# A change to a kernel

A Trainium2 kernel in raw Bass. Each change is traced through the code before it is run; then its result is given, and at the end why.

## The inputs

From the reference program:

~~~python
kernel_name = 'mk_flamingo_gated_d1_seqx_r4_1cbab5'
~~~

The reference program's inputs, by name, type and shape:

~~~text
x: float32 [2, 1024, 256]
ctx_1024: float32 [2, 64, 256]
g_xattn: float32 [1]
g_ffn: float32 [1]
L0_xattn_Wq: float32 [256, 1024]
L0_xattn_Wk: float32 [256, 1024]
L0_xattn_Wv: float32 [256, 1024]
L0_xattn_Wo: float32 [1024, 256]
L0_xattn_bo: float32 [256]
L0_ffn_gate_w: float32 [256, 8]
L0_ffn_w1: float32 [8, 256, 1024]
L0_ffn_b1: float32 [8, 1024]
L0_ffn_w2: float32 [8, 1024, 256]
L0_ffn_b2: float32 [8, 256]
~~~

## The kernel

This version passes the check below. Parts that the changes do not touch are left out, as marked.

~~~python
import concourse.bass as bass
from concourse import mybir
from contextlib import ExitStack
def gated_cross_attention_moe_kernel(nc, x, ctx_tokens, g_xattn, g_ffn, Wq, Wk, Wv, Wo, bo,
                                     gate_w, w1, b1, w2, b2, out):
    f32 = mybir.dt.float32
    f32r = mybir.dt.float32r
    u32 = mybir.dt.uint32
    i32 = mybir.dt.int32
    ALU = mybir.AluOpType
    ACT = mybir.ActivationFunctionType
    AX = mybir.AxisListType.X
    ds = bass.ds
    P = 128
    B, S, D = x.shape
    M = ctx_tokens.shape[1]
    HD = Wq.shape[1]
    DH = 64
    H = HD // DH
    E, _, F = w1.shape
    TOP = 2
    NT = B * S // P
    TB = S // P
    KD = D // P
    NP = HD // P
    NF = F // P
    HM = H * M
    CH = 512
    NCH = S // CH
    BANK = 512
    NQ = B * TOP
    SCALE = DH ** -0.5
    EPS = 1e-5
    LEAD, LAG = 2, 3
    assert 2 * DH == P and 2 * M == P and B * M == P and TOP == 2 and NCH == 2 and KD == 2
    xf = x.rearrange("b s d -> (b s) d")
    cursor = [(nc.sbuf_base + 63) // 64 * 64]
    def place(name, shape, dtype=f32, at=None):
        size = 4
        for n in shape[1:]:
            size *= n
        offset = cursor[0] if at is None else at[0]
        t = nc.alloc_sbuf_tensor_at(name, shape, dtype, offset=offset)
        (cursor if at is None else at)[0] = offset + (size + 31) // 32 * 32
        return t
    xt = place("xt", [P, NT, D])
    yT_hi = place("yT_hi", [P, KD, NT * P], f32r)
    yT_lo = place("yT_lo", [P, KD, NT * P], f32r)
    ident = place("ident", [P, P])
    gate_sb = place("gate_sb", [P, KD, E])
    stats1 = place("stats1", [P, NT, 6])
# ... lines 52 to 57 left out
    dm = place("dm", [P, TB])
    nu = place("nu", [P, TB])
    half_bits = place("half_bits", [P, TB], i32)
    gg = place("gg", [P, 2])
    tg = place("tg", [P, 2])
    mx = place("mx", [P, 2, H])
    sm = place("sm", [P, 2, H])
# ... lines 65 to 71 left out
    ones_row = place("ones_row", [1, P])
# ... lines 73 to 76 left out
    bo_row = place("bo_row", [1, D])
# ... lines 78 to 85 left out
    wqT = place("wqT", [P, NP, D], at=first)
    kbd = place("kbd", [P, NP, B, P], at=first)
    vbd = place("vbd", [P, NP, B, P], at=first)
    ctx_sb = place("ctx_sb", [P, D], at=first)
    ctxT = place("ctxT", [P, KD, P], at=first)
# ... lines 91 to 125 left out
    def as_f32(ap):
        return ap.bitcast(f32)
    stack = ExitStack()
    with stack:
        ps = stack.enter_context(nc.psum_tensor("ps", [P, 8, BANK], f32))
        def sem(name):
            return stack.enter_context(nc.semaphore(name))
        ld_ctx, ld_wk, ld_wq, ld_wv, ld_wo = (sem("ld_" + n) for n in ("ctx", "wk", "wq", "wv", "wo"))
        ld_x = [sem(f"ld_x_{b}") for b in range(B)]
        ld_small, ld_b12 = sem("ld_small"), sem("ld_b12")
        ident_ready, zeros_ready, rows_ready = sem("ident_ready"), sem("zeros_ready"), sem("rows_ready")
        tanh_done, tgbo_ready = sem("tanh_done"), sem("tgbo_ready")
        grp_done, grp_act, grp_dve = sem("grp_done"), sem("grp_act"), sem("grp_dve")
        grp_hi = sem("grp_hi")
        stats_done, ln_step = sem("stats_done"), sem("ln_step")
# ... lines 141 to 158 left out
        FREE_BANKS, FREE_GELS, FREE_SPLITS = 2, 2, 4
        PIECES0 = 4
        Y1_FROM = 5
        MEANS_AT, LOGITS_AT, PROBS_AT, SHARES_AT, SELECT_AT = 8, 10, 11, 12, 14
        PIECES = [0, 0, 0, 0, 2, 1, 1, 1, 1, 2, 2, 1, 2, 1, 2, 0]
        assert sum(PIECES) == len(PIECES) == NCH * NF
        def y1_tiles(n):
            return range(TB + 2 * (n - Y1_FROM), TB + 2 * (n - Y1_FROM) + 2) if Y1_FROM <= n < Y1_FROM + TB // 2 else ()
# ... lines 167 to 173 left out
        FINISH_AT = (1, 1)
        def back_pair(c, f):
            return {(0, 1): 0, (0, 2): 1, (0, 3): 2, (0, 4): 3, (1, 3): 4, (1, 4): 5}.get((c, f))
        def sum_is_through(eng, b, c):
            eng.wait_ge(w2_done, ((b * TOP + TOP - 1) * NCH + c + 1) * NF + FREE_SPLITS)
            if b > 0:
                eng.wait_ge(oTT_done, (b - 1) * (TB // 2) + (c + 1) * (TB // 2 // NCH))
        def over_chunks(eng, q, body):
            if q in (0, NQ - 1):
                for c in range(NCH):
# ... lines 184 to 192 left out
        number = {g: n for n, g in enumerate(groups)}
        EARLY = number[("vT", 0)]
        GRP_BANK = {g: n % 8 if n < EARLY else 4 + (n - EARLY) % 3 for n, g in enumerate(groups)}
        GRP_BEFORE = {g: next((h for h in reversed(groups[:n]) if GRP_BANK[h] == GRP_BANK[g]), None)
                      for n, g in enumerate(groups)}
        reader = {}
        counts = {"act": 0, "dve": 0}
        for kind, i in groups:
            who = "act" if kind in ("kT", "wqT", "vT") and i % 2 == 0 else "dve"
            counts[who] += 1
            reader[(kind, i)] = (who, counts[who])
        def wait_group_read(eng, kind, i):
            who, n = reader[(kind, i)]
            eng.wait_ge(grp_act if who == "act" else grp_dve, n)
        LOGITS = [0, 6]
        STEPS = list(range(-LEAD, NT + LAG))
        Y_FROM = TB + LAG + 1
        ROUTE_AT = Y_FROM + TB // 2
        LOOP0, LOOP1 = LAG + 1, Y_FROM
        assert (LOOP1 - LOOP0) % 2 == 0 and ROUTE_AT == NT
        def run_steps(eng, step, value_groups=lambda: None, norm_begins=lambda: None, route=lambda: None,
                      before_last=lambda s: None):
            for s in STEPS:
                if s == 1:
                    value_groups()
                if s < LOOP0:
                    step(s, s % 2)
            with eng.Fori(0, (LOOP1 - LOOP0) // 2) as i:
                step(LOOP0 + i * 2, 0)
                step(LOOP0 + 1 + i * 2, 1)
            for s in STEPS:
                if s >= LOOP1:
                    if s == Y_FROM:
                        norm_begins()
                    if s == ROUTE_AT:
                        route()
                    if s > ROUTE_AT:
                        before_last(s)
                    step(s, s % 2)
        def norm_tiles(s):
            return range(2 * (s - Y_FROM), 2 * (s - Y_FROM) + 2) if isinstance(s, int) and Y_FROM <= s < ROUTE_AT else ()
        def active(t):
            return not isinstance(t, int) or 0 <= t < NT
        def wait_pos(eng, s, v):
            if not isinstance(v, int) or v > 0:
                eng.wait_ge(s, v)
        block = stack.enter_context(nc.Block())
        @block.sync
        def _(sp):
            def load_x(b):
                sp.dma_start(xt[:, b * TB:(b + 1) * TB, :],
                             xf[b * S:(b + 1) * S, :].rearrange("(t p) d -> p t d", p=P)).then_inc(ld_x[b], 16)
            sp.dma_start(ctx_sb[:, :], ctx_tokens.rearrange("b m d -> (b m) d")).then_inc(ld_ctx, 16)
            sp.dma_start(wk_sb[:, :, :], Wk.rearrange("(k p) n -> p k n", p=P)).then_inc(ld_wk, 16)
            sp.dma_start(wq_sb[:, :, :], Wq.rearrange("(k p) n -> p k n", p=P)).then_inc(ld_wq, 16)
            load_x(0)
            sp.dma_start(wv_sb[:, :, :], Wv.rearrange("(k p) n -> p k n", p=P)).then_inc(ld_wv, 16)
            sp.dma_start(wo_sb[:, :, :], Wo.rearrange("(k p) n -> p k n", p=P)).then_inc(ld_wo, 16)
            load_x(1)
            sp.wait_ge(grp_done, len(groups))
            sp.dma_start(b1_sb[:, :], b1).then_inc(ld_b12, 16)
            sp.dma_start(b2_sb[:, :], b2).then_inc(ld_b12, 16)
            for q in range(NQ):
                b, slot = q // TOP, q % TOP
                if q < TOP:
                    sp.wait_ge(*((x1_done, 1) if slot == 0 else (out_done, NT)))
                else:
                    sp.wait_ge(w_lo_done, PIECES0 + 2 * NCH * NF * (q - TOP))
                sp.wait_ge(idx_ready, b + 1)
                e = sp.value_load(idx[0:1, b, slot:slot + 1], min_val=0, max_val=E - 1)
                sp.dma_start(stage_w1[slot][:, :, :],
                             w1[ds(e, 1), :, :].rearrange("o (k p) n -> p (o k) n", p=P)).then_inc(staged_w1[slot], 16)
                sp.dma_start(stage_w2[slot][:, :, :],
                             w2[ds(e, 1), :, :].rearrange("o (k p) n -> p (o k) n", p=P)).then_inc(staged_w2[slot], 16)
            with sp.Fori(0, NT // 2) as i:
                sp.wait_ge(x2_done, i + 1)
                sp.dma_start(out[ds(i * 2 * P, 2 * P), :].rearrange("(t p) d -> p t d", p=P),
                             xt[:, ds(i * 2, 2), :]).then_inc(stored, 16)
            sp.wait_ge(stored, 16 * (NT // 2))
        @block.gpsimd
        def _(pool):
            nc.gpsimd.memset(ident[:, :], 0.0).then_inc(zeros_ready, 1)
            pool.wait_ge(zeros_ready, 1)
            nc.gpsimd.affine_select(out=ident[:, :], in_=ident[:, :], compare_op=ALU.not_equal, fill=1.0,
                                    base=0, pattern=[[-1, P]], channel_multiplier=1).then_inc(ident_ready, 1)
            nc.gpsimd.memset(kbd[:, :, :, :], 0.0).then_inc(zeros_ready, 1)
            nc.gpsimd.memset(vbd[:, :, :, :], 0.0).then_inc(zeros_ready, 1)
            nc.gpsimd.memset(ones_row[:, :], 1.0)
            for e in range(E):
                last = nc.gpsimd.memset(iota_row[:, e:e + 1], float(e))
            last.then_inc(rows_ready, 1)
            def step(s, par):
                t = s - 1
                if active(t):
                    q = (par - 1) % 2
                    pool.wait_ge(recip_done, t + 1)
                    pr = sx[:, q, :].rearrange("p (h m) -> p h m", m=M)
                    nc.gpsimd.tensor_tensor(pr, pr, rs[:, q, :].unsqueeze(2).broadcast_to([P, H, M]),
                                            ALU.mult).then_inc(mul_done, 1)
                t = s + LEAD
                if active(t):
                    wait_pos(pool, xT_done, t - 1)
                    tile = xt[:, ds(t, 1), :].rearrange("p o d -> p (o d)")
                    nc.gpsimd.tensor_tensor(xn[:, par, :], tile, mean1[:, ds(t, 1)].broadcast_to([P, D]),
                                            ALU.subtract).then_inc(xc_ready, 1)
                    pool.wait_ge(xc_ready, t + 1)
                    nc.gpsimd.tensor_tensor(xn[:, par, :], xn[:, par, :], rstd1[:, ds(t, 1)].broadcast_to([P, D]),
                                            ALU.mult).then_inc(xn_ready, 1)
            pool.wait_ge(ln_ready, 1)
            run_steps(pool, step)
            pool.wait_ge(ln_ready, 3)
            for t in range(TB, NT):
                pool.wait_ge(yT_done, t - 1)
                nc.gpsimd.tensor_tensor(yb[:, t % 2, :], xt[:, t, :], mean2[:, t:t + 1].broadcast_to([P, D]),
                                        ALU.subtract).then_inc(xc_ready, 1)
                pool.wait_ge(xc_ready, NT + t - TB + 1)
                nc.gpsimd.tensor_tensor(yb[:, t % 2, :], yb[:, t % 2, :], rstd2[:, t:t + 1].broadcast_to([P, D]),
                                        ALU.mult).then_inc(y_ready, 1)
        @block.scalar
        def _(act):
            act.dma_start(gg[:, 0:1], g_xattn.rearrange("(o n) -> o n", o=1).broadcast_to([P, 1])).then_inc(ld_small, 16)
            act.dma_start(gg[:, 1:2], g_ffn.rearrange("(o n) -> o n", o=1).broadcast_to([P, 1])).then_inc(ld_small, 16)
            act.dma_start(bo_row[:, :], bo.rearrange("(o n) -> o n", o=1)).then_inc(ld_small, 16)
            act.dma_start(gate_sb[:, :, :], gate_w.rearrange("(k p) e -> p k e", p=P)).then_inc(ld_small, 16)
            def y_high(t, bank, c0, until):
                act.wait_ge(yT_done, until)
                for k in range(KD):
                    last = nc.scalar.activation(yT_hi[:, k, t * P:(t + 1) * P],
                                                ps[:, bank, c0 + k * P:c0 + (k + 1) * P],
                                                ACT.Copy, accum_out=ysum[:, k, t:t + 1])
                last.then_inc(yhi_ready, 1)
            def route(b):
                act.wait_ge(route_sub, b + 1)
                nc.scalar.activation(row[:, 2, :], row[:, 1, :], ACT.Exp).then_inc(route_exp, 1)
            act.wait_ge(rows_ready, 1)
            nc.scalar.activation(warm[:, 0:1], ones_row[:, 0:1], ACT.Exp)
            def group(kind, i):
                n = number[(kind, i)]
                bank = ps[:, GRP_BANK[(kind, i)], :]
                if kind in ("kT", "vT") and i % 2 == 0:
                    act.wait_ge(grp_done, n + 1)
                    act.wait_ge(zeros_ready, 3)
                    dst = kbd if kind == "kT" else vbd
                    for h in range(2):
                        r = slice(h * DH, (h + 1) * DH)
                        last = nc.scalar.activation(
                            dst[r, 4 * i:4 * i + 4, :, h * M:(h + 1) * M],
                            bank[r, :].rearrange("p (m b j) -> p m b j", m=4, b=B), ACT.Copy,
                            scale=SCALE if kind == "kT" else 1.0)
                    last.then_inc(grp_act, 1)
                if kind == "wqT" and i % 2 == 0:
                    act.wait_ge(grp_done, n + 1)
                    nc.scalar.activation(wqT[:, 2 * i:2 * i + 2, :],
                                         bank.rearrange("p (m c) -> p m c", m=2), ACT.Copy).then_inc(grp_act, 1)
                if kind == "A":
                    act.wait_ge(grp_done, n + 1)
                    ct, mp = i // 4, i % 4
                    dst = a_hi[:, ct, :].rearrange("p (b m x) -> p m b x", b=B, x=P)[:, 2 * mp:2 * mp + 2, :, :]
                    nc.scalar.activation(dst, bank.rearrange("p (m b x) -> p m b x", m=2, b=B),
                                         ACT.Copy).then_inc(grp_hi, 1)
                if kind == "VW":
                    act.wait_ge(grp_done, n + 1)
                    nc.scalar.activation(vw[:, 2 * i:2 * i + 2, 0:D], bank.rearrange("p (m n) -> p m n", m=2),
                                         ACT.Copy, scale=tg[:, 0:1]).then_inc(grp_hi, 1)
            for g in groups[:EARLY]:
                group(*g)
            act.wait_ge(ld_small, 64)
            nc.scalar.activation(tg[:, :], gg[:, :], ACT.Tanh).then_inc(tanh_done, 1)
            def value_groups():
                act.wait_ge(tanh_done, 1)
                for g in groups[EARLY:]:
                    group(*g)
            def step(s, par):
                t = s - 2
                if active(t):
                    for half in range(2):
                        act.wait_ge(pT_done, 2 * t + half + 1)
                        if half == 0:
                            wait_pos(act, out_done, t - 1)
                        nc.scalar.activation(pT_hi[:, par, 4 * half:4 * half + 4, :],
                                             ps[:, 4 + half, :].rearrange("p (m i) -> p m i", m=4),
                                             ACT.Copy).then_inc(phi_ready, 1)
                t = s - 1
                if active(t):
                    q = (par - 1) % 2
                    act.wait_ge(sub_done, t + 1)
                    nc.scalar.activation(sx[:, q, 0:BANK], sx[:, q, 0:BANK], ACT.Exp).then_inc(exp_done, 1)
                for y in norm_tiles(s):
                    y_high(y, 7, y % 2 * D, norm_tiles(s)[-1] + 1)
                t = s + 1
                if active(t):
                    q = (par + 1) % 2
                    act.wait_ge(xT_done, t + 1)
                    wait_pos(act, scores_done, t - 1)
                    nc.scalar.activation(xT_hi[:, q, :, :], ps[:, 7, 0:D].rearrange("p (k i) -> p k i", k=KD),
                                         ACT.Copy).then_inc(xhi_ready, 1)
                t = s
                if active(t):
                    act.wait_ge(max_done, t + 1)
                    wait_pos(act, pT_done, 2 * (t - 1))
                    for h in range(H // 2, H):
                        c0 = h * M
                        last = nc.scalar.activation(sx[:, par, c0:c0 + M], ps[:, 2 * par + 1, c0 - BANK:c0 - BANK + M],
                                                    ACT.Exp, bias=mx[:, par, h:h + 1],
                                                    accum_out=sm[:, par, h:h + 1])
                    last.then_inc(head_done, 1)
            def before_last(s):
                if s == ROUTE_AT + 1:
                    nc.scalar.activation(warm[:, 1:2], ones_row[:, 0:1], ACT.Gelu)
# ... lines 402 to 412 left out
            def finish(b, c):
                sum_is_through(act, b, c)
                nc.scalar.activation(oT[:, 0, c * CH:(c + 1) * CH], ps[:, 2 * c, :], ACT.Identity,
                                     bias=b2sel[:, b, 0:1]).then_inc(oT0_ready, 1)
# ... lines 417 to 452 left out
        def _(dve):
            ln = [0]
            def link(ins):
                ln[0] += 1
                ins.then_inc(ln_step, 1)
                dve.wait_ge(ln_step, ln[0])
# ... lines 459 to 475 left out
                        link(stt(nu[:, :], ve[:, :], -0.5, r, ALU.mult, ALU.mult))
                        link(tt(nu[:, :], nu[:, :], r, ALU.mult))
                        link(stt(r, nu[:, :], 1.5, r, ALU.add, ALU.mult))
            def x_stats(b):
                dve.wait_ge(ld_x[b], 16)
                with dve.Fori(0, TB // 4) as i:
                    for j in range(4):
                        t = i * 4 + (b * TB + j)
                        nc.vector.bn_stats(stats1[:, ds(t, 1), :].rearrange("p o s -> p (o s)"),
                                           xt[:, ds(t, 1), :].rearrange("p o d -> p (o d)")).then_inc(stats_done, 1)
            def x_norm(b, parts=range(4)):
                if 0 in parts:
                    dve.wait_ge(stats_done, (b + 1) * TB)
                norm(b, mean1, rstd1, parts)
                if 3 in parts:
                    dve.sem_inc(ln_ready, 1)
            def group(kind, i):
                n = number[(kind, i)]
                bank = ps[:, GRP_BANK[(kind, i)], :]
                if kind == "ctxT":
                    dve.wait_ge(grp_done, n + 1)
                    nc.vector.tensor_copy(ctxT[:, :, :], bank[:, 0:D].rearrange("p (k i) -> p k i", k=KD)).then_inc(grp_dve, 1)
                if kind in ("kT", "vT") and i % 2 == 1:
                    dve.wait_ge(grp_done, n + 1)
                    dve.wait_ge(zeros_ready, 3)
                    dst = kbd if kind == "kT" else vbd
                    for h in range(2):
                        r = slice(h * DH, (h + 1) * DH)
                        last = nc.vector.tensor_scalar(
                            dst[r, 4 * i:4 * i + 4, :, h * M:(h + 1) * M],
                            bank[r, :].rearrange("p (m b j) -> p m b j", m=4, b=B),
                            SCALE if kind == "kT" else 1.0, None, ALU.mult)
                    last.then_inc(grp_dve, 1)
                if kind == "wqT" and i % 2 == 1:
                    dve.wait_ge(grp_done, n + 1)
                    nc.vector.tensor_copy(wqT[:, 2 * i:2 * i + 2, :],
                                          bank.rearrange("p (m c) -> p m c", m=2)).then_inc(grp_dve, 1)
                if kind == "A" and i == 3:
                    x_stats(0)
                    x_norm(0)
                if kind == "A":
                    ct, mp = i // 4, i % 4
                    view = [w[:, ct, :].rearrange("p (b m x) -> p m b x", b=B, x=P)[:, 2 * mp:2 * mp + 2, :, :]
                            for w in (a_hi, a_lo)]
                    dve.wait_ge(grp_hi, i + 1)
                    nc.vector.tensor_tensor(view[1], bank.rearrange("p (m b x) -> p m b x", m=2, b=B),
                                            as_f32(view[0]), ALU.subtract).then_inc(grp_dve, 1)
                if kind == "VW" and i == 0:
                    x_stats(1)
                if kind == "VW":
                    dve.wait_ge(grp_hi, 8 + i + 1)
                    nc.vector.scalar_tensor_tensor(vw[:, 2 * i:2 * i + 2, D:2 * D],
                                                   bank.rearrange("p (m n) -> p m n", m=2), tg[:, 0:1],
                                                   as_f32(vw[:, 2 * i:2 * i + 2, 0:D]), ALU.mult,
                                                   ALU.subtract).then_inc(grp_dve, 1)
            for g in groups[:EARLY]:
                group(*g)
            def value_groups():
                dve.wait_ge(tanh_done, 1)
                nc.vector.tensor_scalar(bo_parts[:, 0:D], bo_row[:, :], tg[0:1, 0:1], None, ALU.mult).then_inc(tgbo_ready, 1)
                dve.wait_ge(tgbo_ready, 1)
                nc.vector.scalar_tensor_tensor(bo_parts[:, D:2 * D], bo_row[:, :], tg[0:1, 0:1],
                                               as_f32(bo_parts[:, 0:D]), ALU.mult, ALU.subtract).then_inc(tgbo_ready, 1)
                dve.wait_ge(rows_ready, 1)
                nc.vector.tensor_copy(one_r[:, :], ones_row[:, :]).then_inc(tgbo_ready, 1)
                for g in groups[EARLY:]:
                    group(*g)
            def step(s, par):
                t = s - LAG
                if active(t):
                    tile = xt[:, ds(t, 1), :].rearrange("p o d -> p (o d)")
                    dve.wait_ge(out_done, t + 1)
                    nc.vector.tensor_tensor(tile, ps[:, 6, D:2 * D], tile, ALU.add).then_inc(x1a_done, 1)
                    dve.wait_ge(x1a_done, t + 1)
                    nc.vector.tensor_tensor(tile, ps[:, 6, 0:D], tile, ALU.add).then_inc(x1_done, 1)
                    dve.wait_ge(x1_done, t + 1)
                    nc.vector.bn_stats(stats2[:, ds(t, 1), :].rearrange("p o s -> p (o s)"), tile).then_inc(stats_done, 1)
                t = s - 2
                if active(t):
                    for half in range(2):
                        dve.wait_ge(phi_ready, 2 * t + half + 1)
                        nc.vector.tensor_tensor(pT_lo[:, par, 4 * half:4 * half + 4, :],
                                                ps[:, 4 + half, :].rearrange("p (m i) -> p m i", m=4),
                                                as_f32(pT_hi[:, par, 4 * half:4 * half + 4, :]),
                                                ALU.subtract).then_inc(plo_ready, 1)
                t = s - 1
                if active(t):
                    q = (par - 1) % 2
                    dve.wait_ge(exp_done, t + 1)
                    nc.vector.tensor_reduce(sm[:, q, 0:H // 2], sx[:, q, 0:BANK].rearrange("p (h m) -> p h m", m=M),
                                            AX, ALU.add).then_inc(sum_done, 1)
                    dve.wait_ge(sum_done, t + 1)
                    dve.wait_ge(head_done, t + 1)
                    wait_pos(dve, mul_done, t - 1)
                    nc.vector.reciprocal(rs[:, q, :], sm[:, q, :]).then_inc(recip_done, 1)
                for y in norm_tiles(s):
                    y_low(y, 7, y % 2 * D, norm_tiles(s)[-1] + 1)
                t = s
                if active(t):
                    dve.wait_ge(scores_done, t + 1)
                    sc = ps[:, 2 * par:2 * par + 2, :].rearrange("p a (h m) -> p (a h) m", m=M)
                    nc.vector.tensor_reduce(mx[:, par, :], sc, AX, ALU.max, negate=True).then_inc(max_done, 1)
                t = s + 1
                if active(t):
                    q = (par + 1) % 2
                    dve.wait_ge(xhi_ready, t + 1)
                    nc.vector.tensor_tensor(xT_lo[:, q, :, :], ps[:, 7, 0:D].rearrange("p (k i) -> p k i", k=KD),
                                            as_f32(xT_hi[:, q, :, :]), ALU.subtract).then_inc(xlo_ready, 1)
                t = s
                if active(t):
                    dve.wait_ge(max_done, t + 1)
                    wait_pos(dve, pT_done, 2 * (t - 1))
                    nc.vector.tensor_tensor(sx[:, par, 0:BANK].rearrange("p (h m) -> p h m", m=M),
                                            sc[:, 0:H // 2, :],
                                            mx[:, par, 0:H // 2].unsqueeze(2).broadcast_to([P, H // 2, M]),
                                            ALU.add).then_inc(sub_done, 1)
                if isinstance(s, int):
                    if 1 <= s <= 3:
                        x_norm(1, [(0,), (1, 2), (3,)][s - 1])
                    for y in norm_tiles(s + 1):
                        y_tile(y, 2 * (s + 1 - Y_FROM))
            def y_tile(t, done):
                wait_pos(dve, yT_done, done)
                nc.vector.tensor_scalar(yb[:, t % 2, :], xt[:, t, :], mean2[:, t:t + 1], rstd2[:, t:t + 1],
                                        ALU.subtract, ALU.mult).then_inc(y_ready, 1)
            def y_low(t, bank, c0, until):
                dve.wait_ge(yhi_ready, until)
                nc.vector.tensor_tensor(yT_lo[:, :, t * P:(t + 1) * P],
                                        ps[:, bank, c0:c0 + D].rearrange("p (k i) -> p k i", k=KD),
                                        as_f32(yT_hi[:, :, t * P:(t + 1) * P]), ALU.subtract).then_inc(ylo_ready, 1)
            def norm_begins():
                dve.wait_ge(stats_done, NT + TB)
                norm(0, mean2, rstd2)
                for y in norm_tiles(Y_FROM):
                    y_tile(y, 0)
            def route_means(b):
                link(nc.vector.tensor_reduce(rep[:, :, b:b + 1], ysum[:, :, b * TB:(b + 1) * TB], AX, ALU.add))
                nc.vector.tensor_scalar(rep[:, :, b:b + 1], rep[:, :, b:b + 1], 1.0 / S, None,
                                        ALU.mult).then_inc(rep_ready, 1)
            def route_max(b):
                dve.wait_ge(logits_done, b + 1)
                lg = ps[0:1, LOGITS[b], 0:E]
                link(nc.vector.tensor_reduce(row[:, 10, 0:1], lg, AX, ALU.max))
                nc.vector.tensor_scalar(row[:, 1, :], lg, row[:, 10, 0:1], None, ALU.subtract).then_inc(route_sub, 1)
# ... lines 620 to 640 left out
            def route_read(b):
                dve.wait_ge(hotT_done, b + 1)
                nc.vector.tensor_copy(hotT[:, :], ps[0:E, LOGITS[b], 16:16 + TOP + 1]).then_inc(hotT_ready, 1)
# ... lines 644 to 650 left out
            def route_first():
                route_means(0)
                route_max(0)
            def w2_low(half):
                rows = slice(half * NF // 2, (half + 1) * NF // 2)
                dve.wait_ge(w_hi_done, 2 + half + 1)
                nc.vector.scalar_tensor_tensor(w2_lo[0][:, rows, :], stage_w2[0][:, rows, :], swt[:, 0:1],
                                               as_f32(w2_hi[0][:, rows, :]), ALU.mult,
                                               ALU.subtract).then_inc(w_lo_done, 1)
# ... lines 660 to 693 left out
            def second_residual(pair):
                tiles = xt[:, 2 * pair:2 * pair + 2, :]
                dve.wait_ge(oTT_done, pair + 1)
                nc.vector.tensor_tensor(tiles, ps[:, 6 + pair % 2, :].rearrange("p (t d) -> p t d", t=2), tiles,
                                        ALU.add).then_inc(x2_done, 1)
            def finish(b, c):
                sum_is_through(dve, b, c)
                nc.vector.tensor_scalar(oT[:, 1, c * CH:(c + 1) * CH], ps[:, 2 * c + 1, :], b2sel[:, b, 1:2],
                                        None, ALU.add).then_inc(oT1_ready, 1)
# ... lines 703 to 743 left out
        def _(pe):
            mm = nc.tensor.matmul
            pe.wait_ge(ident_ready, 1)
            def three(acc, hi_w, lo_w, hi_x, lo_x, start, stop):
                mm(acc, hi_w, hi_x, start=start, stop=False)
                mm(acc, hi_w, lo_x, start=False, stop=False)
                return mm(acc, lo_w, hi_x, start=False, stop=stop)
            def group(kind, i):
                n = number[(kind, i)]
                bank = ps[:, GRP_BANK[(kind, i)], :]
                if GRP_BEFORE[(kind, i)]:
                    wait_group_read(pe, *GRP_BEFORE[(kind, i)])
                if kind == "ctxT":
                    pe.wait_ge(ld_ctx, 16)
                    for k in range(KD):
                        last = nc.tensor.transpose(bank[:, k * P:(k + 1) * P], ctx_sb[:, k * P:(k + 1) * P], ident[:, :])
                if kind in ("kT", "vT"):
                    w_sb = wk_sb if kind == "kT" else wv_sb
                    pe.wait_ge(ld_wk if kind == "kT" else ld_wv, 16)
                    wait_group_read(pe, "ctxT", 0)
                    for m in range(4):
                        for k in range(KD):
                            c0 = (4 * i + m) * P
                            last = mm(bank[:, m * P:(m + 1) * P], w_sb[:, k, c0:c0 + P], ctxT[:, k, :],
                                      start=(k == 0), stop=(k == KD - 1))
                if kind == "wqT":
                    pe.wait_ge(ld_wq, 16)
                    for m in range(2):
                        for k in range(KD):
                            c0 = (2 * i + m) * P
                            last = nc.tensor.transpose(bank[:, (m * KD + k) * P:(m * KD + k + 1) * P],
                                                       wq_sb[:, k, c0:c0 + P], ident[:, :])
                if kind == "A":
                    ct, mp = i // 4, i % 4
                    wait_group_read(pe, "kT", mp // 2)
                    wait_group_read(pe, "wqT", mp)
                    for m in range(2):
                        last = mm(bank[:, m * B * P:(m + 1) * B * P], wqT[:, 2 * mp + m, ct * P:(ct + 1) * P],
                                  kbd[:, 2 * mp + m, :, :].rearrange("p b x -> p (b x)"), start=True, stop=True)
                if kind == "VW":
                    b, mp = i // 4, i % 4
                    pe.wait_ge(ld_wo, 16)
                    wait_group_read(pe, "vT", mp // 2)
                    for m in range(2):
                        last = mm(bank[:, m * D:(m + 1) * D], vbd[:, 2 * mp + m, b, :], wo_sb[:, 2 * mp + m, :],
                                  start=True, stop=True)
                last.then_inc(grp_done, 1)
            for g in groups[:EARLY]:
                group(*g)
            wait_group_read(pe, "A", 0)
            def value_groups():
                for g in groups[EARLY:]:
                    group(*g)
            def step(s, par):
                t = s - 2
                if active(t):
                    pe.wait_ge(mul_done, t + 1)
                    for half in range(2):
                        wait_pos(pe, plo_ready, 2 * t + half - 1)
                        for m in range(4):
                            c0 = (4 * half + m) * P
                            last = nc.tensor.transpose(ps[:, 4 + half, m * P:(m + 1) * P],
                                                       sx[:, par, c0:c0 + P], ident[:, :])
                        last.then_inc(pT_done, 1)
                if isinstance(s, int) and s == ROUTE_AT + 1:
                    route_pick(0)
                for y in norm_tiles(s):
                    pe.wait_ge(xlo_ready, min(s + 1, NT))
                    y_transpose(y, 7, y % 2 * D)
                if isinstance(s, int) and s == 0:
                    wait_group_read(pe, "A", 7)
                t = s
                if active(t):
                    pe.wait_ge(xlo_ready, t + 1)
                    wait_pos(pe, sub_done, t - 1)
                    wait_pos(pe, head_done, t - 1)
                    boff = (t // TB) * HM
                    for c in range(2):
                        for k in range(KD):
                            lo, hi = xT_lo[:, par, k, :], xT_hi[:, par, k, :]
                            wh, wl = (w[:, k, ds(boff + c * BANK, BANK)] for w in (a_hi, a_lo))
                            last = three(ps[:, 2 * par + c, :], hi, lo, wh, wl, k == 0, k == KD - 1)
                    last.then_inc(scores_done, 1)
                t = s + 1
                if active(t):
                    q = (par + 1) % 2
                    pe.wait_ge(xn_ready, t + 1)
                    wait_pos(pe, xlo_ready, t)
                    if len(norm_tiles(s)):
                        pe.wait_ge(ylo_ready, norm_tiles(s)[-1] + 1)
                    for k in range(KD):
                        last = nc.tensor.transpose(ps[:, 7, k * P:(k + 1) * P], xn[:, q, k * P:(k + 1) * P], ident[:, :])
                    last.then_inc(xT_done, 1)
                t = s - 2
                if active(t):
                    wait_pos(pe, x1_done, t)
                    bm = (t // TB) * NP
                    if isinstance(t, int) and t == 0:
                        pe.wait_ge(tgbo_ready, 3)
                    mm(ps[:, 6, :], one_r[:, :], bo_parts[:, :], start=True, stop=False)
                    for m in range(NP):
                        if m % 4 == 0:
                            pe.wait_ge(plo_ready, 2 * t + m // 4 + 1)
                        mm(ps[:, 6, :], pT_hi[:, par, m, :], vw[:, ds(bm + m, 1), :].rearrange("p o n -> p (o n)"),
                           start=False, stop=False)
                        last = mm(ps[:, 6, 0:D], pT_lo[:, par, m, :],
                                  vw[:, ds(bm + m, 1), 0:D].rearrange("p o n -> p (o n)"),
                                  start=False, stop=(m == NP - 1))
                    last.then_inc(out_done, 1)
            def y_transpose(t, bank, c0):
                pe.wait_ge(y_ready, t + 1)
                for k in range(KD):
                    last = nc.tensor.transpose(ps[:, bank, c0 + k * P:c0 + (k + 1) * P],
                                               yb[:, t % 2, k * P:(k + 1) * P], ident[:, :])
                last.then_inc(yT_done, 1)
            def route(b):
                pe.wait_ge(rep_ready, b + 1)
                for k in range(KD):
                    last = mm(ps[0:1, LOGITS[b], 0:E], rep[:, k, b:b + 1], gate_sb[:, k, :],
                              start=(k == 0), stop=(k == KD - 1))
                last.then_inc(logits_done, 1)
            def route_select(b):
                pe.wait_ge(hot_ready, b + 1)
                for r in range(TOP + 1):
                    last = mm(ps[0:E, LOGITS[b], 16 + r:17 + r], hot[:, r, :], ones_row[0:1, 0:1],
                              start=True, stop=True)
                last.then_inc(hotT_done, 1)
            def route_pick(b):
                pe.wait_ge(hotT_ready, b + 1)
                pe.wait_ge(ld_b12, 32)
                sel = ps[:, LOGITS[b] + 1, :]
                for f in range(NF):
# ... lines 876 to 879 left out
            def route_first():
                pe.wait_ge(sub_done, NT - 1)
                pe.wait_ge(head_done, NT - 1)
                pe.wait_ge(ylo_ready, TB)
                route(0)
            def before_last(s):
                if s == ROUTE_AT + 1:
                    route_select(0)
# ... lines 888 to 963 left out
_INS = ["x", "ctx_1024", "g_xattn", "g_ffn", "L0_xattn_Wq", "L0_xattn_Wk", "L0_xattn_Wv", "L0_xattn_Wo",
        "L0_xattn_bo", "L0_ffn_gate_w", "L0_ffn_w1", "L0_ffn_b1", "L0_ffn_w2", "L0_ffn_b2"]
def kernel(**inputs):
# ... lines 967 to 972 left out
    for name in _INS:
        a = _np.ascontiguousarray(inputs[name])
        arrays[f"in_{name}_dram"] = a
        args.append(nc.dram_tensor(f"in_{name}_dram", a.shape, _mybir.dt.from_np(a.dtype), kind="ExternalInput").ap())
    shape = inputs["x"].shape
    out = nc.dram_tensor("out_0_dram", (shape[0] * shape[1], shape[2]), _mybir.dt.float32,
# ... lines 979 to 983 left out
~~~

## The check

Each version is built for the chip and then run in the instruction-level simulator with its race detector on. The run must end, and the outputs must be finite and agree with the reference within bounds. A version can fail by a data race, a semaphore race, a deadlock, NaN or inf, wrong values, a read of memory that it has not written, or a refusal by the build. The simulator fills memory that was never written with NaN and refuses most reads of bytes that still belong to an earlier tile.

## Change 1, to the kernel above

~~~diff
--- before.py
+++ after.py
@@ -32,6 +32,7 @@
     SCALE = DH ** -0.5
     EPS = 1e-5
     LEAD, LAG = 2, 3
+    WARM = 12
     assert 2 * DH == P and 2 * M == P and B * M == P and TOP == 2 and NCH == 2 and KD == 2
     xf = x.rearrange("b s d -> (b s) d")
     cursor = [(nc.sbuf_base + 63) // 64 * 64]
@@ -58,7 +59,8 @@
     dm = place("dm", [P, TB])
     nu = place("nu", [P, TB])
     half_bits = place("half_bits", [P, TB], i32)
-    gg = place("gg", [P, 2])
+    gg = place("gg", [1, 2])
+    tg_row = place("tg_row", [1, 2])
     tg = place("tg", [P, 2])
     mx = place("mx", [P, 2, H])
     sm = place("sm", [P, 2, H])
@@ -131,10 +133,10 @@
         def sem(name):
             return stack.enter_context(nc.semaphore(name))
         ld_ctx, ld_wk, ld_wq, ld_wv, ld_wo = (sem("ld_" + n) for n in ("ctx", "wk", "wq", "wv", "wo"))
-        ld_x = [sem(f"ld_x_{b}") for b in range(B)]
-        ld_small, ld_b12 = sem("ld_small"), sem("ld_b12")
+        ld_x = [sem(f"ld_x_{i}") for i in range(3)]
+        ld_g, ld_bo, ld_gate, ld_b12 = sem("ld_g"), sem("ld_bo"), sem("ld_gate"), sem("ld_b12")
         ident_ready, zeros_ready, rows_ready = sem("ident_ready"), sem("zeros_ready"), sem("rows_ready")
-        tanh_done, tgbo_ready = sem("tanh_done"), sem("tgbo_ready")
+        tanh_done, tg_spread, tg_ready, tgbo_ready = sem("tanh_done"), sem("tg_spread"), sem("tg_ready"), sem("tgbo_ready")
         grp_done, grp_act, grp_dve = sem("grp_done"), sem("grp_act"), sem("grp_dve")
         grp_hi = sem("grp_hi")
         stats_done, ln_step = sem("stats_done"), sem("ln_step")
@@ -198,7 +200,7 @@
         reader = {}
         counts = {"act": 0, "dve": 0}
         for kind, i in groups:
-            who = "act" if kind in ("kT", "wqT", "vT") and i % 2 == 0 else "dve"
+            who = "act" if kind == "kT" or (kind in ("wqT", "vT") and i % 2 == 0) else "dve"
             counts[who] += 1
             reader[(kind, i)] = (who, counts[who])
         def wait_group_read(eng, kind, i):
@@ -210,11 +212,13 @@
         ROUTE_AT = Y_FROM + TB // 2
         LOOP0, LOOP1 = LAG + 1, Y_FROM
         assert (LOOP1 - LOOP0) % 2 == 0 and ROUTE_AT == NT
-        def run_steps(eng, step, value_groups=lambda: None, norm_begins=lambda: None, route=lambda: None,
+        def run_steps(eng, step, value_groups=lambda _: None, norm_begins=lambda: None, route=lambda: None,
                       before_last=lambda s: None):
             for s in STEPS:
-                if s == 1:
-                    value_groups()
+                if s == 0:
+                    value_groups("vT")
+                if s == 2:
+                    value_groups("VW")
                 if s < LOOP0:
                     step(s, s % 2)
             with eng.Fori(0, (LOOP1 - LOOP0) // 2) as i:
@@ -239,16 +243,18 @@
         block = stack.enter_context(nc.Block())
         @block.sync
         def _(sp):
-            def load_x(b):
-                sp.dma_start(xt[:, b * TB:(b + 1) * TB, :],
-                             xf[b * S:(b + 1) * S, :].rearrange("(t p) d -> p t d", p=P)).then_inc(ld_x[b], 16)
+            def load_x(i, t0, t1):
+                sp.dma_start(xt[:, t0:t1, :],
+                             xf[t0 * P:t1 * P, :].rearrange("(t p) d -> p t d", p=P)).then_inc(ld_x[i], 16)
             sp.dma_start(ctx_sb[:, :], ctx_tokens.rearrange("b m d -> (b m) d")).then_inc(ld_ctx, 16)
             sp.dma_start(wk_sb[:, :, :], Wk.rearrange("(k p) n -> p k n", p=P)).then_inc(ld_wk, 16)
             sp.dma_start(wq_sb[:, :, :], Wq.rearrange("(k p) n -> p k n", p=P)).then_inc(ld_wq, 16)
-            load_x(0)
+            load_x(0, 0, TB // 2)
+            load_x(1, TB // 2, TB)
             sp.dma_start(wv_sb[:, :, :], Wv.rearrange("(k p) n -> p k n", p=P)).then_inc(ld_wv, 16)
             sp.dma_start(wo_sb[:, :, :], Wo.rearrange("(k p) n -> p k n", p=P)).then_inc(ld_wo, 16)
-            load_x(1)
+            load_x(2, TB, NT)
+            sp.dma_start(gate_sb[:, :, :], gate_w.rearrange("(k p) e -> p k e", p=P)).then_inc(ld_gate, 16)
             sp.wait_ge(grp_done, len(groups))
             sp.dma_start(b1_sb[:, :], b1).then_inc(ld_b12, 16)
             sp.dma_start(b2_sb[:, :], b2).then_inc(ld_b12, 16)
@@ -275,9 +281,9 @@
             pool.wait_ge(zeros_ready, 1)
             nc.gpsimd.affine_select(out=ident[:, :], in_=ident[:, :], compare_op=ALU.not_equal, fill=1.0,
                                     base=0, pattern=[[-1, P]], channel_multiplier=1).then_inc(ident_ready, 1)
+            nc.gpsimd.memset(ones_row[:, :], 1.0).then_inc(rows_ready, 1)
             nc.gpsimd.memset(kbd[:, :, :, :], 0.0).then_inc(zeros_ready, 1)
             nc.gpsimd.memset(vbd[:, :, :, :], 0.0).then_inc(zeros_ready, 1)
-            nc.gpsimd.memset(ones_row[:, :], 1.0)
             for e in range(E):
                 last = nc.gpsimd.memset(iota_row[:, e:e + 1], float(e))
             last.then_inc(rows_ready, 1)
@@ -310,10 +316,9 @@
                                         ALU.mult).then_inc(y_ready, 1)
         @block.scalar
         def _(act):
-            act.dma_start(gg[:, 0:1], g_xattn.rearrange("(o n) -> o n", o=1).broadcast_to([P, 1])).then_inc(ld_small, 16)
-            act.dma_start(gg[:, 1:2], g_ffn.rearrange("(o n) -> o n", o=1).broadcast_to([P, 1])).then_inc(ld_small, 16)
-            act.dma_start(bo_row[:, :], bo.rearrange("(o n) -> o n", o=1)).then_inc(ld_small, 16)
-            act.dma_start(gate_sb[:, :, :], gate_w.rearrange("(k p) e -> p k e", p=P)).then_inc(ld_small, 16)
+            act.dma_start(gg[:, 0:1], g_xattn.rearrange("(o n) -> o n", o=1)).then_inc(ld_g, 16)
+            act.dma_start(gg[:, 1:2], g_ffn.rearrange("(o n) -> o n", o=1)).then_inc(ld_g, 16)
+            act.dma_start(bo_row[:, :], bo.rearrange("(o n) -> o n", o=1)).then_inc(ld_bo, 16)
             def y_high(t, bank, c0, until):
                 act.wait_ge(yT_done, until)
                 for k in range(KD):
@@ -326,12 +331,14 @@
                 nc.scalar.activation(row[:, 2, :], row[:, 1, :], ACT.Exp).then_inc(route_exp, 1)
             act.wait_ge(rows_ready, 1)
             nc.scalar.activation(warm[:, 0:1], ones_row[:, 0:1], ACT.Exp)
+            act.wait_ge(ld_g, 32)
+            nc.scalar.activation(tg_row[:, :], gg[:, :], ACT.Tanh).then_inc(tanh_done, 1)
             def group(kind, i):
                 n = number[(kind, i)]
                 bank = ps[:, GRP_BANK[(kind, i)], :]
-                if kind in ("kT", "vT") and i % 2 == 0:
+                if kind == "kT" or (kind == "vT" and i % 2 == 0):
                     act.wait_ge(grp_done, n + 1)
-                    act.wait_ge(zeros_ready, 3)
+                    act.wait_ge(zeros_ready, 2 if kind == "kT" else 3)
                     dst = kbd if kind == "kT" else vbd
                     for h in range(2):
                         r = slice(h * DH, (h + 1) * DH)
@@ -352,16 +359,15 @@
                                          ACT.Copy).then_inc(grp_hi, 1)
                 if kind == "VW":
                     act.wait_ge(grp_done, n + 1)
+                    act.wait_ge(tg_ready, 1)
                     nc.scalar.activation(vw[:, 2 * i:2 * i + 2, 0:D], bank.rearrange("p (m n) -> p m n", m=2),
                                          ACT.Copy, scale=tg[:, 0:1]).then_inc(grp_hi, 1)
             for g in groups[:EARLY]:
                 group(*g)
-            act.wait_ge(ld_small, 64)
-            nc.scalar.activation(tg[:, :], gg[:, :], ACT.Tanh).then_inc(tanh_done, 1)
-            def value_groups():
-                act.wait_ge(tanh_done, 1)
+            def value_groups(kind):
                 for g in groups[EARLY:]:
-                    group(*g)
+                    if g[0] == kind:
+                        group(*g)
             def step(s, par):
                 t = s - 2
                 if active(t):
@@ -476,13 +482,10 @@
                         link(stt(nu[:, :], ve[:, :], -0.5, r, ALU.mult, ALU.mult))
                         link(tt(nu[:, :], nu[:, :], r, ALU.mult))
                         link(stt(r, nu[:, :], 1.5, r, ALU.add, ALU.mult))
-            def x_stats(b):
-                dve.wait_ge(ld_x[b], 16)
-                with dve.Fori(0, TB // 4) as i:
-                    for j in range(4):
-                        t = i * 4 + (b * TB + j)
-                        nc.vector.bn_stats(stats1[:, ds(t, 1), :].rearrange("p o s -> p (o s)"),
-                                           xt[:, ds(t, 1), :].rearrange("p o d -> p (o d)")).then_inc(stats_done, 1)
+            def x_stats(i, t0, t1):
+                dve.wait_ge(ld_x[i], 16)
+                for t in range(t0, t1):
+                    nc.vector.bn_stats(stats1[:, t, :], xt[:, t, :]).then_inc(stats_done, 1)
             def x_norm(b, parts=range(4)):
                 if 0 in parts:
                     dve.wait_ge(stats_done, (b + 1) * TB)
@@ -495,24 +498,25 @@
                 if kind == "ctxT":
                     dve.wait_ge(grp_done, n + 1)
                     nc.vector.tensor_copy(ctxT[:, :, :], bank[:, 0:D].rearrange("p (k i) -> p k i", k=KD)).then_inc(grp_dve, 1)
-                if kind in ("kT", "vT") and i % 2 == 1:
+                if kind == "vT" and i % 2 == 1:
                     dve.wait_ge(grp_done, n + 1)
                     dve.wait_ge(zeros_ready, 3)
-                    dst = kbd if kind == "kT" else vbd
                     for h in range(2):
                         r = slice(h * DH, (h + 1) * DH)
                         last = nc.vector.tensor_scalar(
-                            dst[r, 4 * i:4 * i + 4, :, h * M:(h + 1) * M],
-                            bank[r, :].rearrange("p (m b j) -> p m b j", m=4, b=B),
-                            SCALE if kind == "kT" else 1.0, None, ALU.mult)
+                            vbd[r, 4 * i:4 * i + 4, :, h * M:(h + 1) * M],
+                            bank[r, :].rearrange("p (m b j) -> p m b j", m=4, b=B), 1.0, None, ALU.mult)
                     last.then_inc(grp_dve, 1)
                 if kind == "wqT" and i % 2 == 1:
                     dve.wait_ge(grp_done, n + 1)
                     nc.vector.tensor_copy(wqT[:, 2 * i:2 * i + 2, :],
                                           bank.rearrange("p (m c) -> p m c", m=2)).then_inc(grp_dve, 1)
-                if kind == "A" and i == 3:
-                    x_stats(0)
-                    x_norm(0)
+                if kind == "wqT" and i == 3:
+                    x_stats(0, 0, TB // 2)
+                    x_stats(1, TB // 2, TB)
+                    x_norm(0, (0,))
+                if kind == "A" and 1 <= i <= 3:
+                    x_norm(0, (i,))
                 if kind == "A":
                     ct, mp = i // 4, i % 4
                     view = [w[:, ct, :].rearrange("p (b m x) -> p m b x", b=B, x=P)[:, 2 * mp:2 * mp + 2, :, :]
@@ -520,9 +524,8 @@
                     dve.wait_ge(grp_hi, i + 1)
                     nc.vector.tensor_tensor(view[1], bank.rearrange("p (m b x) -> p m b x", m=2, b=B),
                                             as_f32(view[0]), ALU.subtract).then_inc(grp_dve, 1)
-                if kind == "VW" and i == 0:
-                    x_stats(1)
                 if kind == "VW":
+                    dve.wait_ge(tg_ready, 1)
                     dve.wait_ge(grp_hi, 8 + i + 1)
                     nc.vector.scalar_tensor_tensor(vw[:, 2 * i:2 * i + 2, D:2 * D],
                                                    bank.rearrange("p (m n) -> p m n", m=2), tg[:, 0:1],
@@ -530,16 +533,25 @@
                                                    ALU.subtract).then_inc(grp_dve, 1)
             for g in groups[:EARLY]:
                 group(*g)
-            def value_groups():
-                dve.wait_ge(tanh_done, 1)
+                if g == ("ctxT", 0):
+                    dve.wait_ge(tg_spread, 1)
+                    nc.vector.tensor_copy(tg[:, :], ps[:, GRP_BANK[g], D:D + 2]).then_inc(tg_ready, 1)
+            def row_of_bo():
+                dve.wait_ge(tg_ready, 1)
+                dve.wait_ge(ld_bo, 16)
                 nc.vector.tensor_scalar(bo_parts[:, 0:D], bo_row[:, :], tg[0:1, 0:1], None, ALU.mult).then_inc(tgbo_ready, 1)
                 dve.wait_ge(tgbo_ready, 1)
                 nc.vector.scalar_tensor_tensor(bo_parts[:, D:2 * D], bo_row[:, :], tg[0:1, 0:1],
                                                as_f32(bo_parts[:, 0:D]), ALU.mult, ALU.subtract).then_inc(tgbo_ready, 1)
-                dve.wait_ge(rows_ready, 1)
+                dve.wait_ge(rows_ready, 2)
                 nc.vector.tensor_copy(one_r[:, :], ones_row[:, :]).then_inc(tgbo_ready, 1)
+            def value_groups(kind):
                 for g in groups[EARLY:]:
-                    group(*g)
+                    if g[0] == kind:
+                        group(*g)
+                if kind == "VW":
+                    row_of_bo()
+                    x_stats(2, TB, NT)
             def step(s, par):
                 t = s - LAG
                 if active(t):
@@ -590,8 +602,8 @@
                                             mx[:, par, 0:H // 2].unsqueeze(2).broadcast_to([P, H // 2, M]),
                                             ALU.add).then_inc(sub_done, 1)
                 if isinstance(s, int):
-                    if 1 <= s <= 3:
-                        x_norm(1, [(0,), (1, 2), (3,)][s - 1])
+                    if 2 <= s <= 3:
+                        x_norm(1, [(0, 1), (2, 3)][s - 2])
                     for y in norm_tiles(s + 1):
                         y_tile(y, 2 * (s + 1 - Y_FROM))
             def y_tile(t, done):
@@ -744,6 +756,8 @@
         def _(pe):
             mm = nc.tensor.matmul
             pe.wait_ge(ident_ready, 1)
+            for _ in range(WARM):
+                nc.tensor.transpose(ps[:, 7, 0:P], ident[:, :], ident[:, :])
             def three(acc, hi_w, lo_w, hi_x, lo_x, start, stop):
                 mm(acc, hi_w, hi_x, start=start, stop=False)
                 mm(acc, hi_w, lo_x, start=False, stop=False)
@@ -757,6 +771,11 @@
                     pe.wait_ge(ld_ctx, 16)
                     for k in range(KD):
                         last = nc.tensor.transpose(bank[:, k * P:(k + 1) * P], ctx_sb[:, k * P:(k + 1) * P], ident[:, :])
+                    last.then_inc(grp_done, 1)
+                    pe.wait_ge(rows_ready, 1)
+                    pe.wait_ge(tanh_done, 1)
+                    mm(bank[:, D:D + 2], ones_row[:, :], tg_row[:, :], start=True, stop=True).then_inc(tg_spread, 1)
+                    return
                 if kind in ("kT", "vT"):
                     w_sb = wk_sb if kind == "kT" else wv_sb
                     pe.wait_ge(ld_wk if kind == "kT" else ld_wv, 16)
@@ -791,9 +810,10 @@
             for g in groups[:EARLY]:
                 group(*g)
             wait_group_read(pe, "A", 0)
-            def value_groups():
+            def value_groups(kind):
                 for g in groups[EARLY:]:
-                    group(*g)
+                    if g[0] == kind:
+                        group(*g)
             def step(s, par):
                 t = s - 2
                 if active(t):
@@ -858,6 +878,7 @@
                 last.then_inc(yT_done, 1)
             def route(b):
                 pe.wait_ge(rep_ready, b + 1)
+                pe.wait_ge(ld_gate, 16)
                 for k in range(KD):
                     last = mm(ps[0:1, LOGITS[b], 0:E], rep[:, k, b:b + 1], gate_sb[:, k, :],
                               start=(k == 0), stop=(k == KD - 1))
~~~

### Trace

1. The diff, in order.
   - `WARM = 12` is added. `gg` shrinks to [1,2], and `tg_row` [1,2] is new.
   - `ld_x` becomes three semaphores. `ld_small` splits into `ld_g`, `ld_bo` and `ld_gate`. `tg_spread` and `tg_ready` are new.
   - The reader of every kT group becomes ACT, which changes the `grp_act`/`grp_dve` counts.
   - `value_groups` takes a kind: vT groups run before step 0, VW groups before step 2. Before, both ran before step 1.
   - The SP loads of x are split in three, and the `gate_sb` load moves to SP.
   - On Pool, `ones_row` is set earlier with its own `rows_ready` increment.
   - ACT takes tanh early into `tg_row`, kT waits `zeros_ready` 2, and VW waits `tg_ready`.
   - On DVE the statistics are unrolled and moved, `tg` is copied from PSUM, and `row_of_bo` follows VW.
   - On PE there are 12 transposes into bank 7, and a [1,128] by [1,2] matmul into columns D:D+2 of the ctxT bank. `route` waits `ld_gate`.

2. Sizes come first. `y_transpose` and `KD == 2` give D = 256. The pT halves hold four tiles each, so NP = 8. The kT and vT groups take four m each, hence two groups per kind. wqT has four groups, A has eight and VW has eight (`8 + i + 1` on `grp_hi`). The definition of `groups` lies in left-out lines, but the printed indices fix these counts, and `EARLY = number[("vT", 0)]` with `groups[EARLY:]` fixes the tail as vT then VW. Early groups: 1 + 2 + 4 + 8 = 15.

3. Can the new waits on early tanh deadlock? PE's ctxT group waits `rows_ready` 1 and `tanh_done` 1. ACT reaches the Tanh after `rows_ready` 1, from the memset of `ones_row`, and `ld_g` 32, from its own two DMAs. Neither needs PE. DVE waits `tg_spread`, which PE supplies before kT. No cycle forms.

4. Is each new operand written first? `ones_row` is ordered by `rows_ready` 1 and `tg_row` by `tanh_done`. `tg` on all 128 partitions comes from the matmul and copy, ordered for ACT and DVE by `tg_ready`. The matmul has K = 1, output in PSUM and operands in SBUF, so it is legal. Its `start=True` clears written bits in bank 0, but the transposes there are complete results and nothing accumulates on them.

5. Does the new matmul share bank 0 with a reader? PE runs `last.then_inc(grp_done, 1)`, then `mm(bank[:, D:D + 2], ...)` after `rows_ready` and `tanh_done`. DVE runs `dve.wait_ge(grp_done, n + 1)` and `tensor_copy(ctxT, bank[:, 0:D]...)`. With n = 0, `grp_done` 1 releases the copy. `GRP_BANK` of ctxT is 0, so the copy reads columns 0..255 of bank 0 while the matmul writes columns 256..257 of the same bank, on the same 128 partitions.
   PE's two waits are on Pool and ACT; neither depends on the DVE copy. Nothing orders the pair in either direction. The Trainium skill's PSUM page says that a TensorE write and a VectorE access to one bank and quadrant at once raise a collision even on disjoint columns. The overlap depends on when tanh ends against when ctx arrives, so it is a possible conflict that no line excludes.

6. Is the copy of `tg` safe against bank 0's next writer? That is n = 8, whose `GRP_BEFORE` wait is ctxT's `grp_dve` 1, which precedes the `tg` copy. If the order is ctxT, kT, wqT, A, then n = 8 is A1, which also waits for wqT 1, read by DVE after the `tg` copy. That closes it for this order; the exact early order is in left-out lines.

7. Warm transposes: bank 7, PE only, before any group uses it. Early group n = 7 is written by the same engine in order. No reader is involved. Closed.

8. `zeros_ready` 2 for kT: Pool sets ident, then kbd, then vbd, one increment each, so 2 means kbd on an in-order queue. `rows_ready` 2 means the iota row. vT still waits 3.

9. Next, the moved VW groups. Late banks are `4 + (n - EARLY) % 3`: vT0 4, vT1 5, VW0 6, VW1 4, VW2 5, VW3 6, VW4 4, VW5 5, VW6 6, VW7 4. PE's last waits inside the groups: VW5 waits for VW2's read, VW6 for VW3's, VW7 for VW4's. So reads of VW5, VW6 and VW7 remain unwaited when PE leaves `value_groups("VW")`.

10. What does PE do next? `step(2, 0)`: t = s - 2 = 0, `pe.wait_ge(mul_done, 1)`, half 0: `wait_pos(pe, plo_ready, -1)` emits nothing, and four transposes write bank 4. Half 1 has `wait_pos(pe, plo_ready, 0)`, again nothing, and writes bank 5.
    Does `mul_done` 1 imply that VW7 was read? Pool increments it after `recip_done` 1, which DVE produces in step 1 (t = 0). DVE now runs step 1 before `value_groups("VW")`, so `recip_done` 1 precedes all DVE VW reads. ACT likewise runs step 1 (the Exp) before its VW reads. In the old order, VW stood before step 1 on DVE, and that same chain did cover the reads.

11. Hence VW7: PE writes bank 4 and raises `grp_done`; ACT then reads bank 4 into `vw` and DVE reads it again after `grp_hi` 16. PE's transposes into bank 4 need only `mul_done` 1, which may already hold. No wait stands between. This is a write after read with no ordering, on the same bytes (columns 0..511); VW5's bank 5 against half 1 has the same gap.

12. Bank 6: the out matmul at t = 0 waits `tgbo_ready` 3, raised in `row_of_bo` after DVE's VW loop, so VW6 is closed. vT at s = 0: vT0 and vT1 wait through `GRP_BEFORE`, and score banks 0 to 3 are protected by `wait_group_read(pe, "A", 7)`.

13. `x_norm(1)` at s = 2 follows `x_stats(2)` in `value_groups("VW")`. `stats_done` then counts 8 + 8, and step-3 `stats2` increments come later, while part 0 waits for 16 at s = 2. `bo_row` has `ld_bo`, and `gate_sb` has `ld_gate`. These close.

14. Weighing: two unordered PSUM pairs remain. The bank 0 pair is met earliest in time. The bank 4 write over VW7 has no ordering on any path, and its bytes overlap outright. Both are data races that a race detector should report before any values are compared. The forecast is a data race.

Verdict before the run: it fails with a data race (chance of passing: 4 in 100).

### Result

The version failed with a data race.

~~~text
PsumBankConflict: PSUM bank conflict (core 0): PE WRITE(ps) and the earlier DVE READ(ps) both use PSUM bank 0, partitions 0-31, and nothing orders them: the earlier instruction is DVE instruction #1 and engine PE is only synchronized with DVE instructions through #0.
Prior Instruction I-1284 : DVE TensorCopy wait:S[grp_done]>=1 out=[dt.float32@ctxT_92_set:[[256, 128], [1, 256]]] in=[dt.float32@ps_set:[[4096, 128], [1, 256]]]  update:S[grp_dve]++1
Current Instruction I-2812 :  PE Matmult wait:S[tanh_done]>=1 out=[dt.float32@ps_set+256:[[4096, 128], [1, 2]]] in=[dt.float32@tg_row_64_set:[[2, 1], [1, 2]], dt.float32@ones_row_75_set:[[128, 1], [1, 128]]] start_tensor_calc=True stop_tensor_calc=True tile_size=(32, 128) tile_position=(0, 0)  update:S[tg_spread]++1
~~~

## Trying a fix

Step 5 found it: PE's `tg_row` Matmult at `ps` offset 256 lacks a wait for DVE instruction #1, the `ctxT` copy in bank 0; PE knows DVE through #0. Wait for that read. Steps 9 to 11's banks 4 and 5 slip needs a wait for VW7's read.

~~~diff
--- before.py
+++ after.py
@@ -775,4 +775,5 @@
                     pe.wait_ge(rows_ready, 1)
                     pe.wait_ge(tanh_done, 1)
+                    wait_group_read(pe, "ctxT", 0)
                     mm(bank[:, D:D + 2], ones_row[:, :], tg_row[:, :], start=True, stop=True).then_inc(tg_spread, 1)
                     return
@@ -815,4 +816,6 @@
                     if g[0] == kind:
                         group(*g)
+                if kind == "VW":
+                    wait_group_read(pe, "VW", 7)
             def step(s, par):
                 t = s - 2
~~~

`grp_done` is raised before the new wait, so DVE can copy `ctxT` and release PE without a cycle. DVE's VW7 read follows `grp_hi` 16, so its `grp_dve` count covers the ACT and DVE reads of banks 4 to 6; step 1 needs nothing PE issues later. The remaining risk is the `tg` copy in bank 0, covered if the next bank 0 group is likely A1, and tiles sharing bytes in left-out lines. Chance of passing: 85 in 100.

The patched version passed the check.

The run confirms that no reported race is left with both waits in; the patched version was not run on a chip. No run was made with the first wait and without the VW7 wait, so that the second was needed rests on the code. The patch cures the fault. PE can no longer issue the two-column matmul during the `ctxT` copy, and the kT groups behind it wait for that copy anyway. The "likely A1" in the text of the fix is a guess at the left-out order of `groups`.

## Why change 1 failed

By the PSUM page of the Trainium skill, the unit of a conflict between two engines is bank × quadrant, so disjoint columns do not help. The original kernel had no such matmul: `gg` was loaded on all partitions, and PE's next writer of that bank waits through `GRP_BEFORE`.

The moved VW groups need a second rule: a wait orders a bank's reuse only if it depends on the bank's last read. `mul_done` 1 did so while DVE read the VW groups before step 1.

On a chip, overlap in time would raise `PSUM_COLLISION` and can corrupt the copy, by the same page; not run.

The trace in hindsight. The forecast was right. Step 5 decided it: it named the pair, the bank and the columns, and the two waits that order nothing. One count is false: step 14 speaks of two unordered PSUM pairs, but step 11 had named a third, VW5's bank 5 against half 1. Steps 2, 5 and 6 lean on the left-out definition of `groups`, and steps 2 and 6 say so; the message settles that `ctxT` is in bank 0. Recounted, the late banks in step 9 hold, and so does the second fault of steps 10 and 11. The checker stopped before it, so no run showed it; the patched version orders it with `wait_group_read(pe, "VW", 7)`, which by DVE order covers VW5 and VW6 too.

To carry over. When a small matmul is put into spare columns of a PSUM bank, check that waits order it, before or after, against every other engine's access to that bank × quadrant, not just against accesses to the same columns.
